# A change to a kernel

A Trainium2 kernel in raw Bass. Each change is traced through the code before it is run; then its result is given, and at the end why.

## The inputs

From the reference program:

~~~python
kernel_name = 'mk_xattn_ffn_d2_seqx_r4_1a2755'
~~~

The reference program's inputs, by name, type and shape:

~~~text
x: float32 [4, 512, 256]
ctx_1024: float32 [4, 64, 256]
mask_BxS2_bf1: bool [4, 64]
L0_xattn_Wq: float32 [256, 256]
L0_xattn_Wkv: float32 [256, 512]
L0_xattn_Wout: float32 [256, 256]
L0_ffn_rW1: float32 [128, 256]
L0_ffn_rb1: float32 [128]
L0_ffn_ln_g: float32 [128]
L0_ffn_ln_b: float32 [128]
L0_ffn_rW2: float32 [8, 128]
L0_ffn_rb2: float32 [8]
L0_ffn_qW: float32 [8, 256, 256]
L0_ffn_qb: float32 [8, 256]
L0_ffn_kW: float32 [8, 256, 256]
L0_ffn_kb: float32 [8, 256]
L0_ffn_vW: float32 [8, 256, 256]
L0_ffn_vb: float32 [8, 256]
L0_ffn_oW: float32 [8, 256, 256]
L0_ffn_ob: float32 [8, 256]
L1_xattn_Wq: float32 [256, 256]
L1_xattn_Wk: float32 [256, 256]
L1_xattn_Wv: float32 [256, 256]
L1_xattn_Wo: float32 [256, 256]
L1_xattn_pre_g: float32 [256]
L1_xattn_pre_b: float32 [256]
L1_xattn_ln_g: float32 [256]
L1_xattn_ln_b: float32 [256]
L1_ffn_k0: bool [512, 1024]
L1_ffn_k1: bool [1024, 1024]
L1_ffn_k2: bool [1024, 256]
L1_ffn_s0: float32 []
L1_ffn_s1: float32 []
L1_ffn_s2: float32 []
~~~

## The kernel

This version passes the check below. Parts that the changes do not touch are left out, as marked.

~~~python
from contextlib import ExitStack
import numpy as np
import concourse.bass as bass
from concourse import mybir
F32 = mybir.dt.float32
BF16 = mybir.dt.bfloat16
U8 = mybir.dt.uint8
U32 = mybir.dt.uint32
ALU = mybir.AluOpType
ACT = mybir.ActivationFunctionType
AX = mybir.AxisListType
P = 128
B, S, D = 4, 512, 256
T = B * S // P
TB = S // P
KC = D // P
S2 = 64
NCTX = B * S2
H0, H1 = 16, 8
E, HE, DH = 8, 16, 16
R1 = D // 2
FF = 1024
OC = FF // P
EPS = 1e-5
LOWEST = -3.4028234663852886e38
HC = HE // KC
G4 = 4
RING = 6
Q_PARTS, K_PARTS = (0, 0, 0, 1, 1, 2), (0, 1, 2, 0, 1, 0)
SPLIT_ROWS = len(Q_PARTS) * DH
MAX_ROWS = SPLIT_ROWS + 2
def bcast(ap, axis, n):
    ap = ap.unsqueeze(axis)
    shape = list(ap.shape)
    shape[axis] = n
    return ap.broadcast_to(shape)
def by(ap, n):
    dims = " ".join("abcdef"[:len(ap.shape) - 1])
    return ap.rearrange(f"{dims} (g n) -> {dims} g n", n=n)
class Steps:
    def __init__(self, engine, semaphore):
        self.engine, self.semaphore, self.count = engine, semaphore, 0
    def did(self, instruction):
        instruction.then_inc(self.semaphore, 1)
        self.count += 1
    def wait(self):
        self.engine.wait_ge(self.semaphore, self.count)
CONST_WIDTHS = (("ident", P), ("heads16", H0 // KC), ("heads8", H1 // KC), ("first", E), ("eps", 1))
CONST = {name: slice(sum(w for _, w in CONST_WIDTHS[:i]), sum(w for _, w in CONST_WIDTHS[:i + 1]))
         for i, (name, _) in enumerate(CONST_WIDTHS)}
NCONST = sum(w for _, w in CONST_WIDTHS)
class Scope:
    def __init__(self, nc, name, stack):
        self.nc, self.name, self.stack = nc, name, stack
    def sem(self, name):
        return self.stack.enter_context(self.nc.semaphore(f"{self.name}_{name}"))
    def sems(self, names):
        return [self.sem(n) for n in names.split()]
    def sb(self, name, shape, dt=F32):
        return self.stack.enter_context(self.nc.sbuf_tensor(f"{self.name}_{name}", shape, dt))
def context_stage(nc, t, io, name, more):
    with ExitStack() as stack:
        sc = Scope(nc, name, stack)
        loaded, own, var_ready, std_ready, normed, turned, evacuated = sc.sems(
            "loaded own var_ready std_ready normed turned evacuated")
        cx = sc.sb("cx", [P, NCTX // P, D])
        cn = sc.sb("cn", [P, NCTX // P, D])
        mask = sc.sb("mask", [P, NCTX], U8)
        loads = more + [(cx, io["ctx"]), (mask, io["mask"]), (t.pre, io["pre"])]
        block = stack.enter_context(nc.Block())
        @block.sync
        def _(sp):
            for out, src in loads:
                sp.dma_start(out[:], src).then_inc(loaded, 16)
        @block.vector
        def _(dve):
            dve.wait_ge(loaded, 16 * len(loads))
            steps = Steps(dve, own)
            for i in range(NCTX // P):
                steps.did(nc.vector.bn_stats(t.stats[:, i, :], cx[:, i, :]))
            steps.did(nc.vector.tensor_scalar(t.bound[:], mask[:], 0.5, -LOWEST, ALU.subtract, ALU.mult))
            steps.wait()
            steps.did(nc.vector.tensor_scalar(t.bound[:], t.bound[:], 2.0, None, ALU.mult))
            for i in range(NCTX // P):
                last = nc.vector.bn_aggr(t.mv[:, i, :], t.stats[:, i, :])
            last.then_inc(var_ready, 1)
            dve.wait_ge(std_ready, 1)
            steps.did(nc.vector.reciprocal(t.rstd[:, 0:2], t.std[:, 0:2]))
            steps.wait()
            for i in range(NCTX // P):
                last = nc.vector.tensor_scalar(cn[:, i, :], cx[:, i, :], t.mv[:, i, 0:1], t.rstd[:, i:i + 1],
                                               ALU.subtract, ALU.mult)
            last.then_inc(normed, 1)
        @block.scalar
        def _(act):
            act.wait_ge(var_ready, 1)
            nc.scalar.activation(t.std[:, 0:2], t.mv[:, 0:2, 1], ACT.Sqrt, bias=t.eps).then_inc(std_ready, 1)
            for c in range(KC):
                act.wait_ge(turned, c + 1)
# ... lines 100 to 108 left out
        def _(pe):
            pe.wait_ge(loaded, 16 * len(loads))
            for n, src in enumerate((cx, cn)):
                if n:
                    pe.wait_ge(normed, 1)
                for c in range(KC):
                    for i in range(NCTX // P):
                        last = nc.tensor.transpose(t.ps[:, n * KC + c, i * P:(i + 1) * P], src[:, i, c * P:(c + 1) * P],
                                                   t.ident)
                    last.then_inc(turned, 1)
def layernorm_stage(nc, t, name, affine=None, rounds=1):
    with ExitStack() as stack:
        sc = Scope(nc, name, stack)
# ... lines 122 to 148 left out
        def _(act):
            for j in range(rounds * B):
                b = j % B
                act.wait_ge(var_ready, j + 1)
                nc.scalar.activation(t.std[:, b * TB:(b + 1) * TB], t.mv[:, b * TB:(b + 1) * TB, 1], ACT.Sqrt,
                                     bias=t.eps).then_inc(std_ready, 1)
            for b in range(B):
                for c in range(KC):
# ... lines 157 to 164 left out
        def _(pe):
            for b in range(B):
                pe.wait_ge(xn_ready, (rounds - 1) * B + b + 1)
                for c in range(KC):
                    for i in range(TB):
                        last = nc.tensor.transpose(t.ps[:, b * KC + c, i * P:(i + 1) * P],
                                                   xn[:, b * TB + i, c * P:(c + 1) * P], t.ident)
                    last.then_inc(turned, 1)
def context_attention(nc, t, name, heads, weights, order, scale, rotary, keys_in, limit, rows):
    dh, hc = D // heads, heads // KC
    NK = heads * S2
    NC = NK // KC
    NB = NK // P
    sin_cos = ("cos", "sin") if rotary else ("cos",)
    with ExitStack() as outer:
        so = Scope(nc, name, outer)
        W = so.sb("w", [P, KC, len(order), D])
# ... lines 182 to 187 left out
        with ExitStack() as stack:
# ... lines 189 to 193 left out
            def width(job):
                return NCTX if job[0] == "k" else S
            def target(job):
                kind, b, c = job
                return kT[:, c, :] if kind == "k" else qT[:, c, b * S:(b + 1) * S]
            block = stack.enter_context(nc.Block())
            @block.sync
            def _(sp):
                sp.dma_start(W[:], weights).then_inc(loaded, 16)
            @block.tensor
            def _(pe):
                pe.wait_ge(loaded, 16)
                for b in range(B):
# ... lines 207 to 209 left out
                    last.then_inc(v_ready, 1)
                pe.wait_ge(v_taken, B)
                for j, job in enumerate(jobs):
                    kind, b, c = job
# ... lines 214 to 225 left out
            def _(dve):
                nc.vector.memset(vd[:], 0.0).then_inc(zeroed, 1)
                dve.wait_ge(zeroed, 1)
                for b in range(B):
                    dve.wait_ge(v_ready, b + 1)
                    for half in range(2):
                        r = slice(half * 64, half * 64 + 64)
                        last = nc.vector.tensor_copy(by(by(vd[r, b, :], 2 * dh), dh)[:, :, half, :],
                                                     by(by(t.ps[r, b, 0:D], 2 * dh), dh)[:, :, half, :])
                    last.then_inc(v_taken, 1)
                if rotary:
                    for j, job in enumerate(jobs):
# ... lines 238 to 255 left out
                def _(pool):
                    for j, job in enumerate(jobs):
                        pool.wait_ge(taken, j + 1)
                        n = width(job)
                        nc.gpsimd.tensor_tensor(target(job), part[:, j % 2, 0, 0:n], part[:, j % 2, 1, 0:n], ALU.add)\
                            .then_inc(k_sum, 1)
            else:
                @block.scalar
                def _(act):
                    for j, job in enumerate(jobs):
                        act.wait_ge(made, j + 1)
                        nc.scalar.copy(target(job), t.ps[:, 2 * (j % 4), 0:width(job)]).then_inc(taken, 1)
        with ExitStack() as stack:
# ... lines 269 to 277 left out
            LAG = 2
# ... lines 279 to 310 left out
            def _(dve):
                for i in range(T + LAG):
# ... lines 313 to 336 left out
                    if i >= LAG:
# ... lines 338 to 340 left out
                        nc.vector.tensor_tensor(by(o[:, j, :], dh), by(t.ps[:, 6 + j % 2, 0:D], dh),
                                                bcast(rsum[:, j % 2, :], 2, dh), ALU.mult).then_inc(o_taken, 1)
            @block.gpsimd
            def _(pool):
                for i in range(T):
                    pool.wait_ge(max_ready, i + 1)
                    pr = by(prob[:, i % 2, :], S2)
                    nc.gpsimd.tensor_tensor(pr, pr, bcast(mx[:, i % 2, :], 2, S2), ALU.subtract).then_inc(centred, 1)
            @block.scalar
            def _(act):
# ... lines 351 to 363 left out
        with ExitStack() as stack:
# ... lines 365 to 372 left out
            @block.sync
            def _(sp):
                if rows is not None:
                    sp.dma_start(gb[:], rows).then_inc(rows_in, 16)
            @block.tensor
            def _(pe):
# ... lines 379 to 397 left out
            def _(act):
                if rows is not None:
                    act.wait_ge(var_ready, 1)
                    nc.scalar.activation(t.std[:], t.mv[:, :, 1], ACT.Sqrt, bias=t.eps).then_inc(std_ready, 1)
                for i in range(T + 1):
                    if i < T:
# ... lines 404 to 414 left out
            def _(dve):
# ... lines 416 to 427 left out
                for i in range(T + 1):
                    if i < T and rows is not None:
# ... lines 430 to 433 left out
                        steps.wait()
                        nc.vector.tensor_tensor(v, v, gb[:, 1, :], ALU.add).then_inc(normed, 1)
                        dve.wait_ge(normed, i + 1)
                        steps.did(nc.vector.tensor_tensor(t.x[:, i, :], t.x[:, i, :], v, ALU.add))
                    if i:
# ... lines 439 to 442 left out
                        else:
                            dve.wait_ge(gelu_ready, j + 1)
                            steps.wait()
                            y = gl[:, j % 2, :]
                        nc.vector.tensor_tensor(t.x[:, j, :], t.x[:, j, :], y, ALU.add).then_inc(y_taken, 1)
def router_stage(nc, t, io):
    with ExitStack() as stack:
# ... lines 450 to 464 left out
        one = sc.sb("one", [P, T])
# ... lines 466 to 468 left out
        @block.sync
        def _(sp):
            for out, src in loads:
                sp.dma_start(out[:], src).then_inc(loaded, 16)
        @block.tensor
        def _(pe):
# ... lines 475 to 506 left out
        def _(act):
            for b in range(B):
                act.wait_ge(var_ready, b + 1)
                nc.scalar.activation(t.std[:, b * TB:(b + 1) * TB], t.mv[:, b * TB:(b + 1) * TB, 1], ACT.Sqrt,
                                     bias=t.eps).then_inc(std_ready, 1)
            for b in range(B):
                act.wait_ge(turned, b + 1)
# ... lines 514 to 521 left out
        def _(dve):
            steps = Steps(dve, own)
            def step(ins):
                steps.did(ins)
                steps.wait()
# ... lines 527 to 547 left out
            step(nc.vector.tensor_reduce(one[:], lg[:], AX.X, ALU.max))
            nc.vector.tensor_tensor(lg[:], lg[:], bcast(one[:], 2, E), ALU.subtract).then_inc(logits_in, 1)
            dve.wait_ge(exp_ready, 1)
            step(nc.vector.tensor_reduce(one[:], pr[:], AX.X, ALU.add))
# ... lines 552 to 557 left out
                step(nc.vector.tensor_tensor(cand[:], cand[:], bcast(t.const[:, CONST["first"]], 1, T), ALU.mult))
# ... lines 559 to 569 left out
            for k in range(T):
                dve.wait_ge(centred, k + 1)
                nc.vector.tensor_tensor(t.x[:, k, :], t.x[:, k, :],
                                        t.ps[:, 4 + k % 4, 0:D], ALU.add).then_inc(bias_ready, 1)
PAIRS = E * B
def round_steps(n):
    now, before, after, later = (0 <= m < PAIRS for m in (n, n - 1, n + 1, n + 2))
    at = {}
    def put(on, slot, place, *step):
        if on:
            at.setdefault((slot, place), []).append(step)
    for g in range(HE // G4):
        slot, m, on = (G4 * (g + 1), n, now) if g < HE // G4 - 1 else (0, n - 1, before)
# ... lines 583 to 607 left out
ROUNDS = range(-2, PAIRS + 1)
MISC = ("turn_out", "row_max", "turn_norm", "project", "add", "project_v")
MISC_LIST = [s for n in ROUNDS for s in round_steps(n) if s[0] in MISC]
MISC_AT = {step: i for i, step in enumerate(MISC_LIST)}
def ring_slot(n, h):
    k = HE * (n % B) + h
    return (k + k // (HE * B // 2)) % RING
def values_before(n, h):
    k = n * HE + h
    for j in range(k - 1, k - HE - RING, -1):
        if j >= 0 and ring_slot(*divmod(j, HE)) == ring_slot(n, h):
            return j // G4 + 1
    return 0
class Rounds:
    def __init__(self, engine, nc, steps):
        self.engine, self.expert = engine, None
        self.n = 0
        for self.n in range(-2, B):
            self.walk(steps)
        with engine.Fori(1, E - 1) as self.expert:
            for self.n in range(B, 2 * B):
                self.walk(steps)
        self.expert = None
        for self.n in range((E - 1) * B, PAIRS + 1):
            self.walk(steps)
    def walk(self, steps):
        start = steps.get("start")
        if start:
            start(self, self.n)
        for kind, m, arg in round_steps(self.n):
            if kind in steps:
                steps[kind](self, m, arg)
        end = steps.get("end")
        if end:
            end(self, self.n)
    def value(self, count, *args):
        m, rest = args[0], args[1:]
        v = count(m, *rest)
        if self.expert is None:
            return v
        step = count(m + B, *rest) - v
        assert v > 0 and step >= 0 and count(m + 2 * B, *rest) - v == 2 * step
        return self.expert * step + (v - step) if step else v
    def wait(self, semaphore, count, *args):
        v = self.value(count, *args)
        if self.expert is not None or v > 0:
            self.engine.wait_ge(semaphore, v)
    def expert_of(self, m):
        return m // B if self.expert is None else self.expert + (m // B - 1)
def expert_stage(nc, t, io):
    with ExitStack() as stack:
# ... lines 659 to 661 left out
        max_scores, maxed, scores, exped, summed, out_taken = sc.sems("max_scores maxed scores exped summed out_taken")
        misc_made, added, high_ready, rest_ready, mid_ready, low_ready, max_high, max_split, inverse, normed, \
            gate_ready, ones_ready, v_taken, turned_taken, sum_clear = sc.sems(
                "misc_made added high_ready rest_ready mid_ready low_ready max_high max_split inverse normed "
                "gate_ready ones_ready v_taken turned_taken sum_clear")
        QW = 4 * KC * P + 4
        VW = KC * D + D
# ... lines 669 to 672 left out
        ks = [sc.sb(f"ks{i}", [MAX_ROWS, HE, S], BF16) for i in range(2)]
        parts = sc.sb("parts", [P, 4, 3, S], BF16)
        rest = sc.sb("rest", [P, 2, S])
        vs = [sc.sb(f"vs{i}", [P, TB, HE, DH + 1]) for i in range(2)]
        prob = sc.sb("prob", [P, RING, TB, S])
        out_sb = sc.sb("out_sb", [P, 2, S])
        rinv = sc.sb("rinv", [P, TB, G4])
        on = sc.sb("on", [P, TB, D])
# ... lines 681 to 684 left out
        MX = t.ps[:, 0:4, :]
        EX = t.ps[:, 4:6, :]
        OUT = t.ps[:, 6, :]
        SH = t.ps[:, 7, :]
        max_count = lambda m, h, half: m * 2 * HE + 2 * h + half + 1
        score_count = lambda m, h, k: m * HE * TB + h * TB + k + 1
        sum_count = lambda m, g: m * HE // G4 + g + 1
        moved_count = lambda m: 16 * 2 * len(Q_PARTS) * (m + 1)
        max_moved_count = lambda m: 16 * 2 * (m + 1)
        row_count = lambda m, c: m * KC + c + 1
        value_count = lambda m, half: 2 * m + half + 1
        misc_count = lambda m, kind, a: MISC_AT[kind, m, a] + 1
        project_count = lambda m, a: 4 * m + a + 1
        freed = {"turn_out": (normed, sum_count), "row_max": (max_split, row_count), "turn_norm": (turned_taken, row_count),
                 "project": (rest_ready, project_count), "project_v": (v_taken, value_count), "add": (added, value_count)}
        block = stack.enter_context(nc.Block())
        @block.sync
        def _(sp):
            def load_qk(e):
                sp.dma_start(wqk[:], io["e_qk"][e]).then_inc(wqk_in, 16)
            def load_v(e):
                sp.dma_start(wv[:], io["e_v"][e]).then_inc(wv_in, 16)
            def load_o(e):
                sp.dma_start(wo[:], io["e_o"][e]).then_inc(wo_in, 16)
            def move_split(r, m, c):
                r.wait(low_ready, project_count, m, 2 * c + 1)
                if m >= 2:
                    r.wait(scores, score_count, m - 2, HC * (c + 1) - 1, TB - 1)
                for a, (dst, order) in enumerate(((qs[m % 2], Q_PARTS), (ks[m % 2], K_PARTS))):
                    for g, part in enumerate(order):
                        sp.dma_start(dst[g * DH:(g + 1) * DH, c * HC:(c + 1) * HC, :], parts[:, 2 * c + a, part, :])\
                            .then_inc(qk_moved[c], 16)
            def move_max(r, m, c):
                r.wait(max_split, row_count, m, c)
                if m >= 2:
                    r.wait(scores, score_count, m - 2, HC * (c + 1) - 1, TB - 1)
                for a in range(2):
                    sp.dma_start(qs[m % 2][SPLIT_ROWS + a:SPLIT_ROWS + a + 1, c * HC:(c + 1) * HC, :], nm[:, c, a, :])\
                        .then_inc(max_moved[c], 16)
            def start(r, n):
                if 0 <= n + 1 < PAIRS:
                    move_split(r, n + 1, 1)
            def step(r, m, a):
                move_max(r, m, a)
            def projected(r, m, a):
                if a == 1:
                    move_split(r, m, 0)
            def end(r, n):
                m = n + 2
                if m % B == B - 1 and B - 1 <= m < PAIRS - 1:
                    r.wait(rest_ready, project_count, m, 3)
                    load_qk(r.expert_of(m + 1))
                m = n + 1
                if m % B == B - 1 and B - 1 <= m < PAIRS - 1:
                    r.wait(v_taken, value_count, m, 1)
                    load_v(r.expert_of(m + 1))
                m = n - 1
                if m % B == B - 1 and B - 1 <= m < PAIRS - 1:
                    r.wait(misc_made, misc_count, m, "add", 1)
                    load_o(r.expert_of(m + 1))
            load_qk(0)
            load_v(0)
            load_o(0)
            Rounds(sp, nc, {"start": start, "row_max": step, "project": projected, "end": end})
        @block.tensor
        def _(pe):
            def shared(r, kind, m, a):
                at = MISC_AT[kind, m, a]
                if at:
                    kind, m, a = MISC_LIST[at - 1]
                    r.wait(*freed[kind], m, a)
            def maxima(r, m, a):
                h, half = divmod(a, 2)
                if h % HC == 0 and half == 0:
                    r.wait(qk_moved[h // HC], moved_count, m)
                r.wait(maxed, lambda m: max_count(m, h, half) - 2, m)
                for q in range(2 * half, 2 * half + 2):
                    last = nc.tensor.matmul(MX[:, q, :], qs[m % 2][0:SPLIT_ROWS, h, q * P:(q + 1) * P],
                                            ks[m % 2][0:SPLIT_ROWS, h, :], start=True, stop=True)
                last.then_inc(max_scores, 1)
            def attend(r, m, a):
                h, half = divmod(a, 2)
                if h % HC == 0 and half == 0:
                    r.wait(max_moved[h // HC], max_moved_count, m)
                if m == 0 and a == 0:
                    pe.wait_ge(ones_ready, 4)
                for k in (2 * half, 2 * half + 1):
                    r.wait(exped, lambda m: score_count(m, h, k) - 2, m)
                    nc.tensor.matmul(EX[:, k % 2, :], ks[m % 2][:, h, k * P:(k + 1) * P], qs[m % 2][:, h, :],
                                     start=True, stop=True).then_inc(scores, 1)
            def values(r, m, a):
                g, k = divmod(a, TB)
                if k == 0:
                    r.wait(exped, score_count, m, G4 * g + G4 - 1, TB - 1)
                    r.wait(out_taken, lambda m: sum_count(m, g) - 1, m)
                if m == 0 and a == 0:
                    pe.wait_ge(sum_clear, 1)
                if a == 0:
                    r.wait(v_taken, value_count, m, 1)
                for j in range(G4):
                    h = G4 * g + j
# ... lines 786 to 789 left out
            def turn_out(r, m, g):
                shared(r, "turn_out", m, g)
                r.wait(out_taken, sum_count, m, g)
                for q in range(TB):
                    last = nc.tensor.transpose(SH[:, q * P:(q + 1) * P], out_sb[:, g % 2, q * P:(q + 1) * P], t.ident)
                last.then_inc(misc_made, 1)
            def row_max(r, m, c):
                shared(r, "row_max", m, c)
                r.wait(maxed, max_count, m, HC * (c + 1) - 1, 1)
                for q in range(TB):
                    last = nc.tensor.transpose(SH[0:HC, q * P:(q + 1) * P], nmx[:, q, c * HC:(c + 1) * HC], t.ident)
                last.then_inc(misc_made, 1)
            def turn_norm(r, m, c):
                shared(r, "turn_norm", m, c)
                r.wait(normed, lambda m: sum_count(m, 2 * c + 1), m)
                for q in range(TB):
                    last = nc.tensor.transpose(SH[:, q * P:(q + 1) * P], on[:, q, c * P:(c + 1) * P], t.ident)
                last.then_inc(misc_made, 1)
            def project(r, m, a):
                shared(r, "project", m, a)
                c, w = divmod(a, 2)
                if m % B == 0 and a == 0:
                    r.wait(wqk_in, lambda m: 16 * (m // B + 1), m)
                for kc in range(KC):
                    col = ((w * KC + c) * KC + kc) * P
                    last = nc.tensor.matmul(SH, wqk[:, col:col + P], t.xnT[:, kc, (m % B) * S:(m % B + 1) * S],
                                            start=kc == 0, stop=kc == KC - 1)
                last.then_inc(misc_made, 1)
            def project_v(r, m, half):
                shared(r, "project_v", m, half)
                if m % B == 0 and half == 0:
                    r.wait(wv_in, lambda m: 16 * (m // B + 1), m)
                for i in range(2):
                    tok = (m % B) * S + (2 * half + i) * P
                    for kc in range(KC):
                        last = nc.tensor.matmul(SH[:, i * D:(i + 1) * D], t.xnT[:, kc, tok:tok + P],
                                                wv[:, kc * D:(kc + 1) * D], start=kc == 0, stop=kc == KC - 1)
                last.then_inc(misc_made, 1)
            def add(r, m, half):
                shared(r, "add", m, half)
                if half == 0:
                    r.wait(turned_taken, row_count, m, KC - 1)
                    if m % B == 0:
                        r.wait(wo_in, lambda m: 16 * (m // B + 1), m)
                for i in range(2):
                    q = 2 * half + i
                    for kc in range(KC):
                        last = nc.tensor.matmul(SH[:, i * D:(i + 1) * D], onT[:, kc, q * P:(q + 1) * P],
                                                wo[:, kc * D:(kc + 1) * D], start=kc == 0, stop=kc == KC - 1)
                last.then_inc(misc_made, 1)
            Rounds(pe, nc, {"maxima": maxima, "attend": attend, "values": values, "turn_out": turn_out,
                            "row_max": row_max, "turn_norm": turn_norm, "project": project, "project_v": project_v,
                            "add": add})
        @block.scalar
        def _(act):
            def attend(r, m, a):
                h, half = divmod(a, 2)
                if half == 0:
                    r.wait(summed, lambda m: values_before(m, h), m)
                for k in (2 * half, 2 * half + 1):
                    r.wait(scores, score_count, m, h, k)
                    nc.scalar.activation(prob[:, ring_slot(m, h), k, :], EX[:, k % 2, :], ACT.Exp, scale=DH ** -0.5)\
                        .then_inc(exped, 1)
            def project(r, m, a):
                r.wait(misc_made, misc_count, m, "project", a)
                if m >= 1:
                    r.wait(qk_moved[a // 2], moved_count, m - 1)
                w = a % 2
                bias = wqk[:, 4 * KC * P + w * KC + a // 2:4 * KC * P + w * KC + a // 2 + 1]
                nc.scalar.activation(parts[:, a, 0, :], SH, ACT.Identity, bias=bias).then_inc(high_ready, 1)
            def values(r, m, a):
                g, k = divmod(a, TB)
                if k < TB - 1:
                    return
                r.wait(summed, sum_count, m, g)
                if m * HE // G4 + g >= 2:
                    pm, pg = divmod(m * (HE // G4) + g - 2, HE // G4)
                    r.wait(misc_made, lambda x: misc_count(x, "turn_out", pg), pm)
                nc.scalar.copy(out_sb[:, g % 2, :], OUT).then_inc(out_taken, 1)
            def turn_norm(r, m, c):
                r.wait(misc_made, misc_count, m, "turn_norm", c)
                nc.scalar.copy(onT[:, c, :], SH).then_inc(turned_taken, 1)
            Rounds(act, nc, {"attend": attend, "project": project, "values": values, "turn_norm": turn_norm})
        @block.vector
        def _(dve):
            def maxima(r, m, a):
                h, half = divmod(a, 2)
                two = slice(2 * half, 2 * half + 2)
                r.wait(max_scores, max_count, m, h, half)
                nc.vector.tensor_reduce(nmx[:, two, h], MX[:, two, :], AX.X, ALU.max, negate=True).then_inc(maxed, 1)
            def project(r, m, a):
                r.wait(high_ready, project_count, m, a)
                k = 4 * m + a
                if k >= 2:
                    r.wait(low_ready, lambda m: project_count(m, a) - 2, m)
                w = a % 2
                bias = wqk[:, 4 * KC * P + w * KC + a // 2:4 * KC * P + w * KC + a // 2 + 1]
                nc.vector.scalar_tensor_tensor(rest[:, a % 2, :], SH, bias, parts[:, a, 0, :], ALU.add, ALU.subtract)\
                    .then_inc(rest_ready, 1)
            def project_v(r, m, half):
                r.wait(misc_made, misc_count, m, "project_v", half)
                if m >= 2:
                    r.wait(summed, sum_count, m - 2, HE // G4 - 1)
                for i in range(2):
                    last = nc.vector.tensor_tensor(vs[m % 2][:, 2 * half + i, :, 0:DH], by(SH[:, i * D:(i + 1) * D], DH),
                                                   by(wv[:, KC * D:VW], DH), ALU.add)
                last.then_inc(v_taken, 1)
            def row_max(r, m, c):
                r.wait(misc_made, misc_count, m, "row_max", c)
                if m >= 1:
                    r.wait(max_moved[c], max_moved_count, m - 1)
                nc.vector.tensor_copy(nm[:, c, 0, :], SH[0:HC, :]).then_inc(max_high, 1)
                r.wait(max_high, row_count, m, c)
                nc.vector.tensor_tensor(nm[:, c, 1, :], SH[0:HC, :], nm[:, c, 0, :], ALU.subtract).then_inc(max_split, 1)
            def turn_out(r, m, g):
                r.wait(misc_made, misc_count, m, "turn_out", g)
                heads = SH.rearrange("p (q j d) -> p q j d", q=TB, j=G4)
                nc.vector.reciprocal(rinv[:], heads[:, :, :, DH]).then_inc(inverse, 1)
                r.wait(inverse, sum_count, m, g)
                for q in range(TB):
                    last = nc.vector.tensor_tensor(by(on[:, q, g * G4 * DH:(g + 1) * G4 * DH], DH), heads[:, q, :, 0:DH],
                                                   bcast(rinv[:, q, :], 2, DH), ALU.mult)
                last.then_inc(normed, 1)
            def add(r, m, half):
                if half == 0:
                    nc.vector.tensor_copy(gate[:], t.gates[:, r.expert_of(m), (m % B) * TB:(m % B + 1) * TB])\
                        .then_inc(gate_ready, 1)
                r.wait(misc_made, misc_count, m, "add", half)
                r.wait(gate_ready, lambda m: m + 1, m)
                for i in range(2):
                    q = 2 * half + i
                    x = t.x[:, (m % B) * TB + q, :]
                    last = nc.vector.scalar_tensor_tensor(x, SH[:, i * D:(i + 1) * D], gate[:, q:q + 1], x, ALU.mult, ALU.add)
                last.then_inc(added, 1)
            nc.vector.memset(OUT, 0.0).then_inc(sum_clear, 1)
            for i in range(2):
                nc.vector.memset(ks[i][SPLIT_ROWS:MAX_ROWS, :, :], 1.0).then_inc(ones_ready, 1)
                nc.vector.memset(vs[i][:, :, :, DH:DH + 1], 1.0).then_inc(ones_ready, 1)
            Rounds(dve, nc, {"maxima": maxima, "project": project, "project_v": project_v, "row_max": row_max,
                             "turn_out": turn_out, "add": add})
        @block.gpsimd
        def _(pool):
            def project(r, m, a):
                r.wait(rest_ready, project_count, m, a)
                if m >= 1:
                    r.wait(qk_moved[a // 2], moved_count, m - 1)
                nc.gpsimd.tensor_copy(parts[:, a, 1, :], rest[:, a % 2, :]).then_inc(mid_ready, 1)
                r.wait(mid_ready, project_count, m, a)
                nc.gpsimd.tensor_tensor(parts[:, a, 2, :], rest[:, a % 2, :], parts[:, a, 1, :], ALU.subtract)\
                    .then_inc(low_ready, 1)
            Rounds(pool, nc, {"project": project})
def sign_stage(nc, t, io):
    with ExitStack() as stack:
        sc = Scope(nc, "sign", stack)
        loaded, w_ready, x_high, x_rest, x_mid, x_low = sc.sems("loaded w_ready x_high x_rest x_mid x_low")
        made, kept, high, left, mid, low, y_ready, y_added, stored = sc.sems("made kept high left mid low y_ready y_added stored")
        words = [sc.sb(f"words{i}", [P, rows, width // 4], U32)
                 for i, (rows, width) in enumerate(((2 * KC, FF), (OC, FF), (OC, D)))]
        signs = [w[:].bitcast(U8) for w in words]
        w0 = sc.sb("w0", [P, KC, FF], BF16)
        w1 = sc.sb("w1", [P, OC, FF], BF16)
        w2 = sc.sb("w2", [P, OC, D], BF16)
        sv = sc.sb("sv", [P, 3])
        sv4 = sc.sb("sv4", [P, 3])
        xp = sc.sb("xp", [P, 2, 3, KC, S], BF16)
        xr = sc.sb("xr", [P, 2, KC * S])
        hp = [sc.sb(f"hp{i}", [P, 3, OC, S], BF16) for i in range(2)]
        hf = sc.sb("hf", [P, 2, S])
        hr = sc.sb("hr", [P, 2, S])
        loads = list(zip(words, (io["k0"], io["k1"], io["k2"]))) + [(sv, io["sv"])]
        block = stack.enter_context(nc.Block())
        @block.sync
        def _(sp):
            for out, src in loads:
                sp.dma_start(out[:], src).then_inc(loaded, 16)
            for b in range(B):
                sp.wait_ge(y_added, (b + 1) * TB)
                sp.dma_start(io["out"][:, b * TB:(b + 1) * TB, :], t.x[:, b * TB:(b + 1) * TB, :]).then_inc(stored, 16)
            sp.wait_ge(stored, 16 * B)
        @block.gpsimd
        def _(pool):
            for b in range(B):
                xv = xr[:, b % 2, :].rearrange("p (c s) -> p c s", c=KC)
                if b >= 2:
                    pool.wait_ge(made, (2 * (b - 2) + 1) * OC)
                pool.wait_ge(x_rest, b + 1)
                nc.gpsimd.tensor_copy(xp[:, b % 2, 1, :, :], xv).then_inc(x_mid, 1)
                pool.wait_ge(x_mid, b + 1)
                nc.gpsimd.tensor_tensor(xp[:, b % 2, 2, :, :], xv, xp[:, b % 2, 1, :, :], ALU.subtract).then_inc(x_low, 1)
        @block.tensor
        def _(pe):
            pe.wait_ge(w_ready, 3)
            for b in range(B):
                for layer, (w, src, n) in enumerate(((w0, xp[:, b % 2, :, :, :], KC), (w1, hp[0], OC))):
# ... lines 984 to 987 left out
                    for c in range(OC):
# ... lines 989 to 991 left out
                        for k in range(n):
                            for part in range(3):
                                last = nc.tensor.matmul(t.ps[:, u % 4, :], w[:, k, c * P:(c + 1) * P], src[:, part, k, :],
                                                        start=k == 0 and part == 0, stop=k == n - 1 and part == 2)
                        last.then_inc(made, 1)
                pe.wait_ge(low, (2 * b + 2) * OC)
                for i in range(TB):
# ... lines 999 to 1001 left out
                    for k in range(OC):
                        for part in range(3):
                            last = nc.tensor.matmul(t.ps[:, 4 + j % 4, 0:D], hp[1][:, part, k, i * P:(i + 1) * P], w2[:, k, :],
                                                    start=k == 0 and part == 0, stop=k == OC - 1 and part == 2)
                    last.then_inc(y_ready, 1)
        @block.scalar
        def _(act):
            act.wait_ge(w_ready, 3)
            def x_parts(b):
                if b >= 2:
                    act.wait_ge(made, (2 * (b - 2) + 1) * OC)
                nc.scalar.copy(xp[:, b % 2, 0, :, :], t.xnT[:, :, b * S:(b + 1) * S]).then_inc(x_high, 1)
            x_parts(0)
            for b in range(B):
                for layer in range(2):
                    if layer == 0 and b + 1 < B:
                        x_parts(b + 1)
                    for c in range(OC):
# ... lines 1020 to 1025 left out
                        act.wait_ge(kept, u + 1)
                        if c == 0 and b:
                            if layer == 0:
                                act.wait_ge(made, 2 * b * OC)
# ... lines 1030 to 1033 left out
        def _(dve):
            dve.wait_ge(loaded, 16 * len(loads))
            nc.vector.tensor_tensor(w0[:], signs[0][:, 0:KC, :], signs[0][:, KC:2 * KC, :], ALU.subtract)
            nc.vector.tensor_scalar(w1[:], signs[1], 2.0, -1.0, ALU.mult, ALU.add).then_inc(w_ready, 1)
            nc.vector.tensor_scalar(w2[:], signs[2], 2.0, -1.0, ALU.mult, ALU.add).then_inc(w_ready, 1)
            nc.vector.tensor_scalar(sv4[:, 0:1], sv[:, 0:1], 4.0, None, ALU.mult)
            nc.vector.tensor_scalar(sv4[:, 1:2], sv[:, 1:2], 2.0, None, ALU.mult).then_inc(w_ready, 1)
            def x_parts(b):
                xv = xr[:, b % 2, :].rearrange("p (c s) -> p c s", c=KC)
                dve.wait_ge(x_high, b + 1)
                if b >= 2:
                    dve.wait_ge(x_low, b - 1)
                nc.vector.tensor_tensor(xv, t.xnT[:, :, b * S:(b + 1) * S], xp[:, b % 2, 0, :, :], ALU.subtract)\
                    .then_inc(x_rest, 1)
            x_parts(0)
            for b in range(B):
                for layer in range(2):
                    if layer == 0 and b + 1 < B:
                        x_parts(b + 1)
                    for c in range(OC):
                        u = (2 * b + layer) * OC + c
                        dve.wait_ge(high, u + 1)
                        nc.vector.tensor_tensor(hr[:, u % 2, :], hf[:, u % 2, :], hp[layer][:, 0, c, :], ALU.subtract)\
                            .then_inc(left, 1)
                        dve.wait_ge(left, u + 1)
                        nc.vector.tensor_copy(hp[layer][:, 1, c, :], hr[:, u % 2, :]).then_inc(mid, 1)
                        dve.wait_ge(mid, u + 1)
                        nc.vector.tensor_tensor(hp[layer][:, 2, c, :], hr[:, u % 2, :], hp[layer][:, 1, c, :], ALU.subtract)\
                            .then_inc(low, 1)
                for i in range(TB):
                    j = b * TB + i
                    dve.wait_ge(y_ready, j + 1)
                    nc.vector.scalar_tensor_tensor(t.x[:, j, :], t.ps[:, 4 + j % 4, 0:D], sv[:, 2:3], t.x[:, j, :],
                                                   ALU.mult, ALU.add).then_inc(y_added, 1)
class State:
    pass
STAGES = 5
def build(nc, io):
    with ExitStack() as stack:
        sc = Scope(nc, "main", stack)
        t = State()
        t.ps = stack.enter_context(nc.psum_tensor("ps", [P, 8, 512], F32))
        t.const = sc.sb("const", [P, NCONST])
        t.x = sc.sb("x", [P, T, D])
        t.xnT = sc.sb("xnT", [P, KC, B * S])
        t.gates = sc.sb("gates", [P, E, T])
        t.stats = sc.sb("stats", [P, T, 6])
        t.mv = sc.sb("mv", [P, T, 2])
        t.std = sc.sb("std", [P, T])
        t.rstd = sc.sb("rstd", [P, T])
        t.ident = t.const[:, CONST["ident"]]
        t.eps = t.const[:, CONST["eps"]]
        t.heads = {16: t.const[:, CONST["heads16"]], 8: t.const[:, CONST["heads8"]]}
        for layer in range(2):
            with ExitStack() as inner:
                si = Scope(nc, f"context{layer}", inner)
                t.ctxT = si.sb("ctxT", [P, KC, NCTX])
                t.ctxT2 = si.sb("ctxT2", [P, KC, B, 2, S2])
                t.ctxnT = si.sb("ctxnT", [P, KC, NCTX])
                t.bound = si.sb("bound", [P, NCTX])
                t.pre = si.sb("pre", [P, 2, KC])
                if layer == 0:
                    rot = si.sb("rot", [P, 2, S])
                    t.rot = [rot[:, 0, :], rot[:, 1, :]]
                    context_stage(nc, t, io, "load0", [(t.const, io["const"]), (t.x, io["x"]), (rot, io["rot"])])
                    layernorm_stage(nc, t, "ln0")
                    context_attention(nc, t, "attn0", H0, io["a0"], ("q", "qrot", "k", "krot", "v", "o"),
                                      (D // H0) ** -0.5, True, t.ctxT, None, None)
                elif STAGES >= 3:
                    context_stage(nc, t, io, "load1", [])
                    layernorm_stage(nc, t, "ln2", (t.pre[:, 0, :], t.pre[:, 1, :]), 2)
                    context_attention(nc, t, "attn1", H1, io["a1"], ("q", "k", "v", "o"), D ** -0.5, False, t.ctxnT,
                                      1e4 * D ** 0.5, io["a1_rows"])
            if layer == 0 and STAGES >= 2:
                layernorm_stage(nc, t, "ln1")
                router_stage(nc, t, io)
                expert_stage(nc, t, io)
        if STAGES >= 4:
            layernorm_stage(nc, t, "ln3")
            sign_stage(nc, t, io)
        else:
            done = sc.sem("done")
            with nc.Block() as block:
                @block.sync
                def _(sp):
                    sp.dma_start(io["out"], t.x[:]).then_inc(done, 16)
                    sp.wait_ge(done, 16)
def constants():
    const = np.zeros((P, NCONST), np.float32)
    rows = np.arange(P)
    const[:, CONST["ident"]] = np.eye(P)
    for heads in (H0, H1):
        const[:, CONST[f"heads{heads}"]] = rows[:, None] // (D // heads) == np.arange(heads // KC)[None]
    const[:, CONST["first"]] = np.arange(E, 0, -1)
    const[:, CONST["eps"]] = EPS
    dh = D // H0
    div = np.exp(np.arange(0, dh, 2, dtype=np.float32) * np.float32(-np.log(10000.0) / dh))
    angle = (np.arange(S, dtype=np.float32)[:, None] * div).T
    which = rows % dh
    sign = np.where(which < dh // 2, -1, 1).astype(np.float32)[:, None]
    rot = np.stack([np.cos(angle)[which % (dh // 2)], np.sin(angle)[which % (dh // 2)] * sign], 1)
    return const, rot.astype(np.float32)
def lay_out(i):
    f = lambda name: np.asarray(i[name])
    chunks = lambda w: w.reshape(w.shape[0] // P, P, -1).transpose(1, 0, 2)
    rep = lambda row: np.broadcast_to(row, (P,) + row.shape)
    cols = lambda v: v.reshape(-1, P).T
    a = {}
    a["const"], a["rot"] = constants()
    a["x"] = f("x").reshape(T, P, D).transpose(1, 0, 2)
    a["ctx"] = f("ctx_1024").reshape(NCTX // P, P, D).transpose(1, 0, 2)
    a["mask"] = rep(f("mask_BxS2_bf1").view(np.uint8).reshape(NCTX))
    a["pre"] = np.stack([cols(f("L1_xattn_pre_g")), cols(f("L1_xattn_pre_b"))], 1)
    dh = D // H0
    turn = (np.arange(D) // dh) * dh + (np.arange(D) + dh // 2) % dh
    wq, wkv, wo = f("L0_xattn_Wq"), f("L0_xattn_Wkv"), f("L0_xattn_Wout")
    a["a0"] = np.stack([chunks(w) for w in (wq, wq[:, turn], wkv[:, :D], wkv[:, :D][:, turn], wkv[:, D:], wo)], 2)
    a["a1"] = np.stack([chunks(f(f"L1_xattn_W{n}")) for n in "qkvo"], 2)
    a["a1_rows"] = np.stack([rep(f("L1_xattn_ln_g")), rep(f("L1_xattn_ln_b"))], 1)
    a["rW1"] = chunks(f("L0_ffn_rW1").T)
    a["r_rows"] = np.concatenate([rep(f("L0_ffn_rb1")), rep(f("L0_ffn_rb2"))], 1)
    a["r_cols"] = np.concatenate([f("L0_ffn_ln_g")[:, None], f("L0_ffn_ln_b")[:, None], f("L0_ffn_rW2").T], 1)
    a["ob"] = f("L0_ffn_ob")
    order = np.arange(D).reshape(KC, HC, DH).transpose(0, 2, 1).reshape(KC, P)
    qk, biases = [], []
    for n in "qk":
        w = f(f"L0_ffn_{n}W").transpose(0, 2, 1)
        w = w.reshape(E, KC, P, D)[:, :, :, order]
        qk.append(w.transpose(0, 2, 3, 1, 4).reshape(E, P, -1))
        biases.append(f(f"L0_ffn_{n}b")[:, order].transpose(0, 2, 1))
    a["e_qk"] = np.concatenate(qk + biases, 2)
    wide = lambda w: w.transpose(0, 2, 1).reshape(E, KC, P, D).transpose(0, 2, 1, 3).reshape(E, P, KC * D)
    a["e_v"] = np.concatenate([wide(f("L0_ffn_vW")), np.broadcast_to(f("L0_ffn_vb")[:, None], (E, P, D))], 2)
    a["e_o"] = wide(f("L0_ffn_oW"))
    for n in range(3):
        a[f"k{n}"] = np.ascontiguousarray(chunks(f(f"L1_ffn_k{n}").view(np.uint8))).view(np.uint32)
    a["sv"] = np.stack([np.broadcast_to(f(f"L1_ffn_s{n}").reshape(()), (P,)) for n in range(3)], 1)
    return {n: np.ascontiguousarray(v) for n, v in a.items()}
def kernel(**inputs):
    import concourse.bacc as bacc
    from concourse.bass_utils import run_bass_kernel_spmd
    arrays = lay_out(inputs)
    nc = bacc.Bacc("TRN2", target_bir_lowering=False, num_devices=1)
    io = {n: nc.dram_tensor(f"in_{n}", v.shape, mybir.dt.from_np(v.dtype), kind="ExternalInput").ap()
          for n, v in arrays.items()}
    io["out"] = nc.dram_tensor("out_x", (P, T, D), F32, kind="ExternalOutput").ap()
    build(nc, io)
    r = run_bass_kernel_spmd(nc, [{f"in_{n}": v for n, v in arrays.items()}], core_ids=[0])
    out = r.results[0]["out_x"]
    return np.ascontiguousarray(out.transpose(1, 0, 2)).reshape(B, S, D)
~~~

## The check

Each version is built for the chip and then run in the instruction-level simulator with its race detector on. The run must end, and the outputs must be finite and agree with the reference within bounds. A version can fail by a data race, a semaphore race, a deadlock, NaN or inf, wrong values, a read of memory that it has not written, or a refusal by the build. The simulator fills memory that was never written with NaN and refuses most reads of bytes that still belong to an earlier tile. The race detector takes semaphore waits and drains, with what follows from them, as order. Queue order serves between TensorE's matmuls and transposes, except in the row-tile case below; on another engine it does not order a compute instruction's write after an earlier compute instruction's read, whatever the distance. It also counts as data races, when nothing orders them, two engines on one PSUM bank and 32-partition quadrant, reads included; two matmuls from different row tiles of one tiling mode into one bank and quadrant; and two Pool instructions in which different Q7 cores both read or both write the same 16 partitions, the cores being counted from each operand's start partition. A wait on an engine's compute instruction covers its earlier compute instructions. Most reads of SBUF or PSUM bytes last written under another tensor's name are refused, padding included.

## Change 1, to the kernel above

~~~diff
--- before.py
+++ after.py
@@ -730,18 +730,15 @@
                 if a == 1:
                     move_split(r, m, 0)
             def end(r, n):
-                m = n + 2
-                if m % B == B - 1 and B - 1 <= m < PAIRS - 1:
-                    r.wait(rest_ready, project_count, m, 3)
-                    load_qk(r.expert_of(m + 1))
-                m = n + 1
-                if m % B == B - 1 and B - 1 <= m < PAIRS - 1:
-                    r.wait(v_taken, value_count, m, 1)
-                    load_v(r.expert_of(m + 1))
-                m = n - 1
-                if m % B == B - 1 and B - 1 <= m < PAIRS - 1:
-                    r.wait(misc_made, misc_count, m, "add", 1)
-                    load_o(r.expert_of(m + 1))
+                for m, semaphore, count, last, load in ((n + 2, rest_ready, project_count, 3, load_qk),
+                                                        (n + 1, v_taken, value_count, 1, load_v),
+                                                        (n - 1, misc_made, lambda m, a: misc_count(m, "add", a), 1, load_o)):
+                    if m % B == B - 1 and B - 1 <= m < PAIRS - 1:
+                        expert = r.expert_of(m + 1)
+                        if r.expert is not None:
+                            expert = sp.snap(expert)
+                        r.wait(semaphore, count, m, last)
+                        load(expert)
             load_qk(0)
             load_v(0)
             load_o(0)
@@ -933,7 +930,8 @@
                 r.wait(rest_ready, project_count, m, a)
                 if m >= 1:
                     r.wait(qk_moved[a // 2], moved_count, m - 1)
-                nc.gpsimd.tensor_copy(parts[:, a, 1, :], rest[:, a % 2, :]).then_inc(mid_ready, 1)
+                nc.gpsimd.tensor_tensor(parts[:, a, 1, :], rest[:, a % 2, :], rest[:, a % 2, :], ALU.max)\
+                    .then_inc(mid_ready, 1)
                 r.wait(mid_ready, project_count, m, a)
                 nc.gpsimd.tensor_tensor(parts[:, a, 2, :], rest[:, a % 2, :], parts[:, a, 1, :], ALU.subtract)\
                     .then_inc(low_ready, 1)
~~~

### Trace

1. The diff, hunk by hunk.
   - Hunk 1, sync queue, `end(r, n)`. Three written-out blocks become one loop over five-field tuples. It touches the waits on `rest_ready`, `v_taken` and `misc_made`, the loads of `wqk`, `wv` and `wo`, and the index into `io["e_qk"]`, `io["e_v"]` and `io["e_o"]`. The expert index is computed before the wait and, inside the `Fori`, passed through `sp.snap`.
   - Hunk 2, Pool queue, `project`. The write of `parts[:, a, 1, :]` changes from `tensor_copy` of `rest[:, a % 2, :]` to `tensor_tensor` of that slice with itself under `ALU.max`. The semaphore `mid_ready` keeps its one increment per call.

2. Hunk 1, Python binding. The tuple is built from `n + 2`, `n + 1` and `n - 1` before the loop body runs, so rebinding `m` in the loop does not disturb the later entries. `r.wait(semaphore, count, m, last)` reaches `value(count, m, last)`, which calls `count(m, last)`. `project_count(m, 3)` and `value_count(m, 1)` are the old calls. The third is `lambda m, a: misc_count(m, "add", a)`; its own parameter `m` hides the loop variable, so no late binding arises. It gives `MISC_AT["add", m, 1] + 1`, the old value. Each helper is called once, in the same order: qk, v, o.

3. Hunk 1, static prologue, n = -2..3. The test `m % B == B - 1 and B - 1 <= m < PAIRS - 1` has B = 4 and PAIRS = 32.
   - n = 1: m = 3 for qk. `expert_of(4)` with `self.expert` None is 4 // 4 = 1. The wait is `rest_ready >= 4*3 + 3 + 1 = 16`, then `load_qk(1)`.
   - n = 2: m = 3 for v. The wait is `v_taken >= 8`, then `load_v(1)`.
   - The third entry would need n = 4, which is in the loop.
   - `if r.expert is not None` is false here, so a plain int goes to the load.

4. Hunk 1, the `Fori(1, E - 1)` body, n = 4..7, register e = 1..6.
   - n = 4: m = n - 1 = 3, `expert_of(4)` = e + (1 - 1) = e. `load_o(e)` follows the wait for pair 4(e - 1) + 3, the last pair of expert e - 1.
   - n = 5: m = 7, `expert_of(8)` = e + 1. `rest_ready` has v = 32 and step = 48 - 32 = 16, so the wait is 16e + 16: 32 at e = 1, 80 at e = 4 and 112 at e = 6.
   - n = 6: m = 7 again, index e + 1. `v_taken` has v = 16 and step 8, so the wait is 8e + 8.
   The largest index is 7 at e = 6, inside E = 8. The assertion in `value` sees the same counts as before.

5. Hunk 1, static tail, n = 28..32. For qk m is 30..34; m = 31 fails `m < PAIRS - 1`. For v m is 29..33 and 31 fails likewise. For o, n = 28 gives m = 27, `expert_of(28)` = 7, `load_o(7)`. Every expert 0..7 is loaded once per weight, so `wqk_in`, `wv_in` and `wo_in` still reach 16 * 8.

6. Does moving the index computation ahead of the wait expose anything? The snap is register work on the sync sequencer. It reads the loop register and no SBUF, PSUM or DRAM byte, and the DMA into `wqk`, `wv` or `wo` stays behind its wait. Does the snapped value go stale? The register belongs to the queue whose `Fori` runs, because `Rounds(sp, nc, ...)` opens the loop on `sp`, and `sp.snap` is called on that same engine. The snap stands in the body, so it is executed again for each e, and the loop register changes only at the back edge. The value is used in the statement after the wait. The operand is an expression for e + 1, and at n = 4 e + 0. Such expressions are already lowered for DMA indices and semaphore thresholds on this queue. Whether the builder keeps the range of a snapped value for the index bound is not shown by the printed lines; the actual values are 1..7. At most three snaps occur in one body trace, a small register demand. This remains the one builder-side uncertainty.

7. Does the weight overwrite still respect all readers? `load_qk` waits for `rest_ready` of m's projection 3. DVE waits there on `high_ready` for the ACT bias read, and ACT waits on `misc_made` for the matmuls. DVE itself reads the bias in the instruction that increments `rest_ready`. `load_v` waits on the DVE instruction that reads the bias row of `wv`, itself after `misc_made`. `load_o` waits on the PE increment for "add" 1, the last reader of `wo` for that expert. Each wait still stands directly before its load.

8. Hunk 2, legality. Input: `rest` [128, 2, 512] fp32 in SBUF, slice [128, 512], given twice. Output: `parts` [128, 4, 3, 512] bf16 in SBUF, slice [128, 512]. No PSUM operand appears, which the Trainium skill forbids for this engine. The next instruction is already a Pool `tensor_tensor` with fp32 and bf16 inputs and a bf16 output, so the dtype mix is no new kind. `max` is among the elementwise operations the Trainium skill treats as runnable there, only slower than on VectorE. All operands start at partition 0, so core k serves partitions 16k..16k+15 in both instructions, and no two cores meet on one group.

9. Hunk 2, values. max(x, x) = x in fp32, rounded to bf16 on write exactly as the copy rounds. A signed zero or negative x is unchanged in value. The low part is then x minus the rounded mid part, as before. No non-finite value arises from a finite one.

10. Hunk 2, ordering.
   - m = 0, a = 0: Pool waits `rest_ready >= 1`, writes the mid part, `mid_ready` becomes 1, waits for 1, subtracts, `low_ready` becomes 1.
   - a = 2 reuses `rest` slot 0. DVE waits `low_ready >= 3 - 2 = 1`. The subtract that raises it is behind the wait on `mid_ready`, so both reads by the new instruction have completed before DVE rewrites the slot.
   - m = 1, a = 0: Pool waits `qk_moved[0] >= 16*2*6 = 192`, so the DMA reads of `parts[:, 0, 1, :]` are over.
   - m = 31, a = 3: the wait is 4*31 + 3 + 1 = 128 on `rest_ready` and `mid_ready`, one increment per call.
   The second input adds a read of the same bytes under the same ordering. Contention with VectorE over the shared SBUF port costs time only, since one side blocks until the other finishes.

11. Weighing. Loads, thresholds and indices are identical in all three phases, and the new Pool instruction yields the same bytes. The riskiest new access is the DMA indexed by the snapped expert. It is closed by `expert = sp.snap(expert)` standing inside the body on the engine that owns the loop, with values 1..7 against E = 8. The hoisted register work shares no memory with the wait. The forecast is a pass, with a small remainder for a build refusal around the snap or the Pool `max`.

Verdict before the run: it passes the check (chance of passing: 84 in 100).

### Result

The version was refused by the build.

~~~text
AssertionError: tensor_tensor on nc.gpsimd: max with in0 dt.float32, in1 dt.float32 and out dt.bfloat16 has no Pool-engine datapath: with a floating-point out the Pool engine runs only pow, or add, subtract and mult on floating-point inputs (neuron-cc: NCC_IBIR766 "the Pool engine only supports pow/add/subtract/mult for float TensorTensor", or NCC_IXCG966 / NCC_IXCG083 when in0 is a 32- or 64-bit integer); use nc.vector.tensor_tensor
  line 938, in _: Rounds(pool, nc, {"project": project})
  line 626, in __init__: self.walk(steps)
  line 639, in walk: steps[kind](self, m, arg)
  line 933, in project: nc.gpsimd.tensor_tensor(parts[:, a, 1, :], rest[:, a % 2, :], rest[:, a % 2, :], ALU.max)\
~~~

## Trying a fix

The build refuses the Pool `tensor_tensor` with `ALU.max`, `in0` and `in1` float32 and `out` bfloat16: with a floating-point output, Pool runs only pow, or add, subtract and mult on floating-point inputs. Hunk 2 brought that call into `project`, reached from `Rounds(pool, nc, {"project": project})`; `rest` is F32 and `parts` is BF16. Step 8 took `max` as legal, but the accepted neighbour uses `ALU.subtract`, so only its dtype mix carries over. A repair must write x, rounded to bf16, on Pool and keep the one increment of `mid_ready`. None of the four permitted operations gives x from x twice, and a constant operand would need storage and ordering. So only this faulty line returns to `tensor_copy`; hunk 1 stays. No other printed Pool call uses `max`.

~~~diff
--- before.py
+++ after.py
@@ -931,6 +931,5 @@
                 if m >= 1:
                     r.wait(qk_moved[a // 2], moved_count, m - 1)
-                nc.gpsimd.tensor_tensor(parts[:, a, 1, :], rest[:, a % 2, :], rest[:, a % 2, :], ALU.max)\
-                    .then_inc(mid_ready, 1)
+                nc.gpsimd.tensor_copy(parts[:, a, 1, :], rest[:, a % 2, :]).then_inc(mid_ready, 1)
                 r.wait(mid_ready, project_count, m, a)
                 nc.gpsimd.tensor_tensor(parts[:, a, 2, :], rest[:, a % 2, :], parts[:, a, 1, :], ALU.subtract)\
~~~

The copy is the form that passed in the kernel before the change, with the same slices, waits and single increment, so the refused operation is gone and no new storage or count appears. The remaining risk is hunk 1: lowering or bounding the DMA index from `sp.snap(expert)` may fail later. The sync body precedes the Pool body in the code and likely was traced without complaint, and the values stay in 1..7. A pass is expected. Chance of passing: 91 in 100.

The patched version passed the check.

The run confirms that the build accepts the kernel with `tensor_copy` back and the snapped index kept; it was not run on a chip. The patch cures the fault for the check and gives up all of hunk 2. "A constant operand would need storage and ordering" is false: `np.arange(E, 0, -1)` already ends in a 1 inside `t.const`, loaded in the first `context_stage`. DVE waits on `loaded` there, and Pool waits on `rest_ready` from DVE, so that load is already ordered before Pool's read. "A repair must write x, rounded to bf16, on Pool" is also too strict: the message itself names `nc.vector.tensor_tensor`. No other printed place needs mending.

## Why change 1 failed

Whether Pool has a datapath for a `tensor_tensor` depends on the operation together with the input and output dtypes; this rule comes from the builder's message. The builder asserts it when the instruction is created, in the static walk before the `Fori`, so no semaphore or value matters. Before the change the line was `nc.gpsimd.tensor_copy`, no `tensor_tensor`, and so outside this restriction.

On a chip. The build refuses this version, so no program exists and nothing reaches a chip.

The trace in hindsight. Step 8 went wrong. It said "`max` is among the elementwise operations the Trainium skill treats as runnable there". The page "GPSIMD Engine Reference" names "Elementwise add/mul/max on a tile" in a row that says to use VectorE and not GPSIMD. That is advice on which engine to choose, not leave to run `max` on Pool. The printed code held a hint: the other Pool `tensor_tensor` calls shown use only `ALU.add` and `ALU.subtract`, while `ALU.max` appears on `nc.vector`. That hint alone proves no rule.

Step 11 left a remainder for "a build refusal around the snap or the Pool `max`", yet gave it little weight. Its claim that "the new Pool instruction yields the same bytes" was false, since the builder made no such instruction. Step 6 was false where it called the snap "the one builder-side uncertainty": the Pool `max` was another. The snap itself was no fault: the patched version still has it and passed. The counts in steps 3 to 5 and 10 hold on recount.

To carry over. When a change puts a `tensor_tensor` on Pool, or gives one there a new ALU operation or dtype, check operation, input dtypes and output dtype together: with a floating-point output only `pow`, or add, subtract and mult on floating-point inputs, is accepted. A legal neighbour with another operation does not settle it.
